# A change to a kernel

A Trainium2 kernel in raw Bass. Each change is traced through the code before it is run; then its result is given, and at the end why.

## The inputs

From the reference program:

~~~python
kernel_name = 'mk_recurrent_d1_jaxref_r2_1e5ea2'
~~~

The reference program's inputs, by name, type and shape:

~~~text
L0_attn_x: float32 [16, 1024, 512]
L0_attn_W_el: float32 [512, 24]
L0_attn_b_el: float32 [24]
L0_attn_W_le: float32 [24, 512]
L0_attn_b_le: float32 [512]
L0_ffn_router_w: float32 [8, 512]
L0_ffn_expert_weights: float32 [8, 512, 512]
~~~

## The kernel

This version passes the check below. Parts that the changes do not touch are left out, as marked.

~~~python
import math
from contextlib import ExitStack
import numpy as np
import concourse.bass as bass
from concourse import mybir
F32 = mybir.dt.float32
F16 = mybir.dt.float16
I32 = mybir.dt.int32
BF16 = mybir.dt.bfloat16
ALU = mybir.AluOpType
ACT = mybir.ActivationFunctionType
AXX = mybir.AxisListType.X
RMAX = bass.bass_isa.ReduceOp.max
P = 128
HALVES = 2
GOLAY_N, GOLAY_R = 24, 12
XS = 1024.0
CS = 16384.0
WS = 16384.0
EPS = 1e-5
INFO_W = 64
GT = 4
U = 4
BLOCKS = (2, 4, 8, 16, 32)
def fourier_constants(E):
    H = E // 2
    n = np.arange(H)
# ... lines 28 to 37 left out
    C = E // P
# ... lines 39 to 45 left out
def pair_path(NE):
    path = []
    for head in (0, *range(NE - 1, 1, -1)):
        path += [(head, b) for b in range(1, NE if head == 0 else head)]
    return path
def routing_constants(NE, cap, TB):
# ... lines 52 to 58 left out
    carry = np.tile(np.arange(TB) > 0, len(path))
# ... lines 60 to 64 left out
def build(nc, x_in, W_el, b_el, W_le, b_le, router_w, experts, consts, out):
    B, S, E = x_in.shape
    NE = experts.shape[0]
    N = B * S
    T = N // P
    C = E // P
    H = E // 2
    CH = H // P
    Q = H // 2
    TB = U * GT
    R = T // TB
    assert R == NE and Q == P
    NL = NE + GOLAY_N
    LH = 2
    NQ = NE * (NE - 1) // 2
    PATH = pair_path(NE)
    EXPERT_ORDER = (*range(1, NE), 0)
    DIFF_AT = (6, 1, 3, 4, 5, 0, 2, 7)
    LOW_AT = {1: 4, 2: 5, 3: 6, 9: 7}
    FIRST_TOKEN = (R - 1) * P * TB - 1
    NX = NQ
    NT = NX + T
    assert NX % U == 0 and T % U == 0 and T == P
    XR = NX // U
    MR = NT // U
    TROWS = NQ * T + 2 * P
    FILLS = 3
# ... lines 92 to 94 left out
    info_dram = nc.dram_tensor("token_info", (N, INFO_W), F32, kind="Internal").ap()
    info_tiles = info_dram.rearrange("(i k p q) w -> p i k (q w)", p=P, k=U, q=GT)
    pair_tokens = nc.dram_tensor("pair_tokens", (TROWS, P), I32, kind="Internal").ap()
    pair_slots = pair_tokens.rearrange("r (c o) -> (r c) o", o=1)
    extra_dram = nc.dram_tensor("extra_sums", (NX, P, E), F32, kind="Internal").ap()
    ctx = ExitStack()
    with ctx:
        def sb(name, shape, dt=F32):
            return ctx.enter_context(nc.sbuf_tensor(name, shape, dt))
        def sem(name):
            return ctx.enter_context(nc.semaphore(name))
# ... lines 106 to 110 left out
        CW = NE + 4 * NQ + NQ * TB + P + 2 + NQ + P
# ... lines 112 to 121 left out
        avg = sb("avg", [P, P])
        norm2 = sb("norm2", [P, NE])
        norm_all = sb("norm_all", [P, NE])
        wscale = sb("wscale", [P, NE, 2])
        unscale = sb("unscale", [P, NE])
        bel = sb("bel", [P, GOLAY_N])
        info = sb("info", [P, TB, INFO_W])
        lat = sb("lat", [P, NL, TB])
        latT = sb("latT", [P, 2, GT * P])
        st6 = sb("st6", [P, TB, 6])
        dev = sb("dev", [P, 4, TB])
        mean2 = sb("mean2", [P, 2, TB])
        rt1 = sb("rt1", [P, 4, TB])
        minus2r = sb("minus2r", [P, TB])
        rsc = sb("rsc", [P, 5, NE, TB])
        rsm = sb("rsm", [P, 15, TB])
        bits = sb("bits", [P, GOLAY_N, TB], F16)
# ... lines 139 to 171 left out
        inf2 = sb("inf2", [P, U, INFO_W])
        psum = ctx.enter_context(nc.psum_tensor("banks", [P, 8, 512], F32))
# ... lines 174 to 213 left out
        (m1, m2, _, _, zs, d2, e2, p1, p2, den, w1, w2, nlow, nhigh, slotf) = (rsm[:, i] for i in range(15))
        oh12, ux12 = marks[:, 2:4], rsc[:, 3:5]
        p12, w12 = (rsm[:, i:i + 2] for i in (7, 10))
        tokTl = latT[:, 0, 2 * P:3 * P]
        tokTf = latT[:, 0, 0:2 * P].rearrange("p (h t) -> p h t", h=2)
        to_tile = latT[:, 1, 0:2 * NT].rearrange("p (h t) -> p h t", h=2)
        onehot = xT4[:, :, :, :].rearrange("p b c n -> p (b c n)")[:, 0:T * 2 * NE].rearrange(
            "p (t s e) -> p t s e", s=2, e=NE)
        info_bits = info[:, :, 16:64].bitcast(BF16).rearrange("p t (g c) -> p t g c", g=3)
        def two(t, i):
            return t[:, i:i + 2 * E].rearrange("p (s e) -> p s e", s=2)
        def two16(t, i):
            return t[:, i:i + E].bitcast(F16).rearrange("p (s e) -> p s e", s=2)
        x2 = xb[:, 0:U * E].rearrange("p (s e) -> p s e", s=U)
        raw2, uv2, o2, ysb2, s2, sg2 = (two(xb, U * E + 2 * E * i) for i in range(6))
        yp2 = raw2[:, :, H:E]
        z2, t2, g2 = (two(arena, 2 * E * i) for i in range(3))
        NB = 2 * C + 1
        HB = NB * P // 2
# ... lines 233 to 237 left out
        bits2 = [t[:, 2 * E:2 * E + 96].bitcast(BF16) for t in parts[0:2]]
# ... lines 239 to 250 left out
        v["mv"] = v["mv"].rearrange("p (r k) -> p r k", r=2)
        def sems(names):
            return [sem(x) for x in names.split()]
        ld_x01, ld_cst, ld_small, ld_router = sems("ld_x01 ld_cst ld_small ld_router")
# ... lines 255 to 262 left out
        norm_ready, norm_red, norm_root, wsc_ready, wpm_ready, whi_ready, wsum_ready, wlo_ready = sems(
            "norm_ready norm_red norm_root wsc_ready wpm_ready whi_ready wsum_ready wlo_ready")
        sort_init, iota_ready = sems("sort_init iota_ready")
        t1_done, t1_copied, mm1_done, latT_copied, back_done, lat_copied = sems(
            "t1_done t1_copied mm1_done latT_copied back_done lat_copied")
        stats_ready, aggr_ready, var_ready, sd_ready, newton, rstd_ready = sems(
            "stats_ready aggr_ready var_ready sd_ready newton rstd_ready")
        route_a, route_c, route_d, dx_ready, exp_ready, corr_ready, bits_copied = sems(
            "route_a route_c route_d dx_ready exp_ready corr_ready bits_copied")
        pairs_ready, rank_mm, slot_ready, info_ready, info_stored = sems(
            "pairs_ready rank_mm slot_ready info_ready info_stored")
        scattered = [sem(f"scattered{b}") for b in range(2)]
        o_seen = sem("o_seen")
        last_marks, last_mm = sems("last_marks last_mm")
        wdiff_ready, wadd_ready = sems("wdiff_ready wadd_ready")
        rows_ready, rows_loaded, rows_float, exps_mm, toks_mm, diag_ready, spread_mm, tiles_ready = sems(
            "rows_ready rows_loaded rows_float exps_mm toks_mm diag_ready spread_mm tiles_ready")
        ld_x2 = [sem(f"ld_x2_{i}") for i in range(U)]
        ld_e = [sem(f"ld_e{i}") for i in range(U)]
        stored = [sem(f"stored{i}") for i in range(2)]
# ... lines 283 to 289 left out
        bits_in, pad_ready, e_done, t_ready, z_ready, g_ready, y_done, y_copied, s_ready, sg_ready, o_ready = sems(
            "bits_in pad_ready e_done t_ready z_ready g_ready y_done y_copied s_ready sg_ready o_ready")
        yp_ready = sem("yp_ready")
        TURN = (0, 1, 3, 5)
        NORM_ROOT_AT = (R - 2, U - 1)
        block = ctx.enter_context(nc.Block())
        def after(eng, s, v):
            if isinstance(v, int) and v <= 0:
                return
            eng.wait_ge(s, v)
        def rounds(step):
            for i in range(R):
                for k in range(U):
                    step(i, k, last=(i == R - 1))
        def turned_early(i, k):
            return i == 0 and k == 0
        def main_rounds(eng, step):
            for k in range(U):
                step(XR, k)
            with eng.Fori(XR + 1, MR - 1) as i:
                for k in range(U):
                    step(i, k)
            for k in range(U):
                step(MR - 1, k, last=True)
        def first_main(i):
            return isinstance(i, int) and i == XR
        def extra(i):
            return isinstance(i, int) and i < XR
        def ring(i, k):
            return (i * U + k) % 4 if extra(i) else k % 2
        def turns_before(i, k):
            return 16 * ((i - XR) * (U // 2) + k // 2)
        def parts_free(eng, i, k):
            if extra(i) or (first_main(i) and k < 2):
                after(eng, uvT_done, i * U + k - 3)
            else:
                eng.wait_ge(turned[k % 2], turns_before(i, k))
        def at(i, k, ahead):
            return i + (k + ahead) // U, (k + ahead) % U
        @block.sync
        def _(sp):
            def load(i, k):
                after(sp, t1_done, GT * ((i - 1) * U + k + 1))
                after(sp, stats_ready, (i - 1) * U + k + 1)
                sp.dma_start(xbuf[:, k], x_tiles[:, i, k]).then_inc(ld_x[k], 16)
            def load_expert(e):
                if e == LH:
                    sp.wait_ge(pool_halves, 1)
                after(sp, wpm_ready, e - LH)
                after(sp, norm_ready, e - LH + 1)
                sp.dma_start(raw[:, e % LH], experts[e].rearrange("(c p) o -> p c o", p=P)).then_inc(ld_w[e % LH], 16)
# ... lines 341 to 348 left out
            for g in range(3):
                sp.dma_start(wle[32 * g:32 * g + GOLAY_N, :], W_le).then_inc(ld_small, 16)
                sp.dma_start(wle[32 * g + GOLAY_N:32 * g + GOLAY_N + 1, :], b_le.rearrange("(a e) -> a e", a=1)).then_inc(ld_small, 16)
            load_expert(0)
            load_expert(1)
# ... lines 354 to 370 left out
            def turn_main(i, k):
                m, b = (i - XR) * U + k, k % 2
                sp.wait_ge(split_ready, i * U + k + 1)
                sp.sem_inc(split_seen, 1)
                sp.wait_ge(bits_in, m + 1)
                sp.sem_inc(bits_seen, 1)
                if first_main(i) and k < 2:
                    sp.wait_ge(x_done, NX - 4 + k + 1)
                else:
                    sp.wait_ge(y_done, m - 1)
                sp.sem_inc(y_seen, 1)
                sp.dma_start_transpose(facing[b], parts[b]).then_inc(turned[b], 16)
            def extra_sum(i, k):
                m = (i - XR) * U + k
                if not first_main(i):
                    sp.wait_ge(t_ready, m - U + 1)
                    sp.sem_inc(sum_seen, 1)
                which = sp.value_load(tile_exp[0:1, 2, bass.ds(m, 1)], min_val=0, max_val=NX - 1)
                sp.dma_start(ebuf[:, k], extra_dram[bass.ds(which, 1)].rearrange("o p e -> p (o e)")).then_inc(ld_e[k], 16)
            def step(i, k, last=False):
                if not (last and k + 2 >= U):
                    turn_main(*at(i, k, 2))
                    extra_sum(*at(i, k, 2))
# ... lines 394 to 405 left out
        def _(pool):
            G = nc.gpsimd
            n = [0]
            def link(ins):
                n[0] += 1
                ins.then_inc(pch, 1)
                pool.wait_ge(pch, n[0])
# ... lines 413 to 420 left out
            G.tensor_copy(ident_b[:, :], ident[:, :])
            G.tensor_copy(ident_h[:, :], ident[:, :]).then_inc(ident_ready, 1)
            def token_ids(i, buf):
                G.iota(tok[:, buf, :], pattern=[[P * GT, U], [1, GT]], base=i * P * TB - FIRST_TOKEN,
                       channel_multiplier=GT).then_inc(iota_ready, 1)
            token_ids(R - 1, 1)
            link(G.memset(info[:, :, :], 0.0))
            G.memset(info_bits[:, :, :, GOLAY_N:GOLAY_N + 1], 1.0).then_inc(info_init, 1)
            def halves(e):
                w = raw[:, e % LH]
                pool.wait_ge(ld_w[e % LH], 16 * (e // LH + 1))
                G.tensor_tensor(diff[:, DIFF_AT[e]], w[:, 0:CH], w[:, CH:C], ALU.subtract).then_inc(wdiff_ready, 1)
                pool.wait_ge(wdiff_ready, 1)
                pool.wait_ge(norm_ready, e + 1)
                G.tensor_tensor(w[:, 0:CH], w[:, 0:CH], w[:, CH:C], ALU.add).then_inc(wadd_ready, 1)
                pool.wait_ge(wadd_ready, 1)
                G.tensor_tensor(quart[:, e, 0], w[:, 0], w[:, 1], ALU.add)
                G.tensor_tensor(quart[:, e, 1], w[:, 0], w[:, 1], ALU.subtract).then_inc(pool_halves, 1)
            def scatter(i, buf):
                after(pool, scattered[buf], 16 * TB * (i // 2))
                token_ids(i, buf)
                pool.wait_ge(iota_ready, i + 2)
                pool.wait_ge(slot_ready, i + 1)
                for t in range(TB):
                    pool.indirect_dma_start(
                        out=pair_slots, out_offset=bass.IndirectOffsetOnAxis(ap=slot[:, buf, t:t + 1], axis=0),
                        in_=tok[:, buf, t:t + 1], in_offset=None).then_inc(scattered[buf], 16)
# ... lines 448 to 452 left out
            for b in range(2):
                pool.wait_ge(scattered[b], 16 * TB * (R // 2 - b))
            pool.wait_ge(rows_ready, 1)
            for h in range(2):
                pool.indirect_dma_start(out=tokT[:, h], out_offset=None, in_=pair_tokens,
                                        in_offset=bass.IndirectOffsetOnAxis(ap=trow[:, h:h + 1], axis=1)).then_inc(rows_loaded, 16)
            pool.wait_ge(info_stored, 16 * R)
            def gather(k):
                tokens = bass.IndirectOffsetOnAxis(ap=gidx[:, k:k + 1], axis=0)
                pool.indirect_dma_start(out=x2[:, k], out_offset=None, in_=x_rows, in_offset=tokens,
                                        bounds_check=N - 1, oob_is_err=False).then_inc(ld_x2[k], 16)
                pool.indirect_dma_start(out=inf2[:, k], out_offset=None, in_=info_dram, in_offset=tokens,
                                        bounds_check=N - 1, oob_is_err=False).then_inc(ld_x2[k], 16)
            def scatter_out(k):
                pool.indirect_dma_start(out=out_rows, out_offset=bass.IndirectOffsetOnAxis(ap=sidx[:, k:k + 1], axis=0),
                                        in_=o2[:, k % 2], in_offset=None,
                                        bounds_check=N - 1, oob_is_err=False).then_inc(stored[k % 2], 16)
            def extra_coef(n):
                k = n % U
                pool.wait_ge(ld_x2[k], 32 * (n // U + 1))
                after(pool, x_scaled, n - U + 1)
                c = 8 + PATH[n][1]
                G.tensor_tensor(cab[:, k, 0:1], inf2[:, k, c:c + 1], tq[:, 7, n:n + 1], ALU.mult).then_inc(coef_ready, 1)
            def main_coef(i, k):
                m = (i - XR) * U + k
                pool.wait_ge(ld_x2[k], 32 * (i + 1))
                if not (first_main(i) and k < 2):
                    pool.wait_ge(coef_sum, m - 1)
                G.tensor_tensor(ctmp[:, k % 2], onehot[:, bass.ds(m, 1)].rearrange("p o s e -> p (o s) e"),
                                inf2[:, k, 8:8 + NE].unsqueeze(1).broadcast_to([P, 2, NE]), ALU.mult).then_inc(coef_mul, 1)
            def extra_prepare(n):
                if n + 1 < NX:
                    extra_coef(n + 1)
                pool.wait_ge(gidx_ready, n + U + 1)
                pool.wait_ge(split_ready, n + 1)
                pool.wait_ge(coef_ready, n + 1)
                gather(n % U)
            def step(i, k, last=False):
                m, j, b = (i - XR) * U + k, i * U + k, k % 2
                pool.wait_ge(sg_ready, m + 1)
                if not (first_main(i) and k < 2):
                    pool.wait_ge(stored[b], 16 * ((i - XR) * (U // 2) + k // 2))
                G.tensor_tensor(o2[:, b], sg2[:, b], x2[:, k], ALU.add).then_inc(o_ready, 1)
                if not (last and k + 2 >= U):
                    main_coef(*at(i, k, 2))
                pool.wait_ge(sidx_ready, m + 1)
                if not last:
                    pool.wait_ge(gidx_ready, j + U + 1)
                pool.wait_ge(o_ready, m + 1)
                pool.sem_inc(o_seen, 1)
                if not last:
                    gather(k)
                scatter_out(k)
# ... lines 506 to 519 left out
        def _(act):
            def turn_copy(i, k, q):
                t = (i * U + k) * GT + q
                act.wait_ge(t1_done, t + 1)
                if q == 0:
                    after(act, mm1_done, i * U + k - 1)
                nc.scalar.activation(xT4[:, k % 2, :, q * P:(q + 1) * P], psum[:, TURN[q]].rearrange("p (c n) -> p c n", c=C),
                                     ACT.Copy).then_inc(t1_copied, 1)
            def norm(e):
                act.wait_ge(ld_w[e % LH], 16 * (e // LH + 1))
                nc.scalar.activation(w_lo[:, e].bitcast(BF16), raw[:, e % LH], ACT.Square,
                                     accum_out=norm2[:, e:e + 1]).then_inc(norm_ready, 1)
# ... lines 532 to 555 left out
            nc.scalar.activation(wcat[:, :, 0:NE], psum[:, 4, H:H + C * NE].rearrange("p (c n) -> p c n", c=C),
                                 ACT.Copy, scale=-0.5).then_inc(m_copied, 1)
            norm(1)
            def high(e):
                nc.scalar.activation(w_hi[:, e, 0:CH], quart[:, e], ACT.Copy, scale=wscale[:, e, 1:2])
                nc.scalar.activation(w_hi[:, e, CH:C], diff[:, DIFF_AT[e]], ACT.Copy, scale=wscale[:, e, 0:1]).then_inc(whi_ready, 1)
            def latT_copy(i, k):
                g = i * U + k
                act.wait_ge(mm1_done, g + 1)
                after(act, back_done, g - 1)
                nc.scalar.activation(latT[:, k % 2], psum[:, 2], ACT.Copy).then_inc(latT_copied, 1)
            def exps(n):
                act.wait_ge(dx_ready, n + 1)
                nc.scalar.activation(ex, dl, ACT.Exp)
                nc.scalar.activation(e2, d2, ACT.Exp).then_inc(exp_ready, 1)
            def bits_copy(n):
                act.wait_ge(corr_ready, n + 1)
                after(act, info_stored, 16 * n)
                for c in range(3):
                    last = nc.scalar.activation(info_bits[:, :, c, 0:GOLAY_N], bits.rearrange("p n t -> p t n"), ACT.Copy)
                last.then_inc(bits_copied, 1)
            def info_store(n):
                act.wait_ge(info_ready, n + 1)
                act.wait_ge(bits_copied, n + 1)
                act.dma_start(info_tiles[:, n], info[:, :, :].rearrange("p (k q) w -> p k (q w)", k=U)).then_inc(info_stored, 16)
            NORM_AT = {(0, 2): 2, (1, 0): 3, (2, 0): 4, (3, 0): 5, (4, 0): 6, (5, 0): 7}
            def step1(i, k, last):
                ahead = not (last and k + 1 >= U)
                if ahead and not turned_early(i, k):
                    turn_copy(*at(i, k, 1), 0)
                    turn_copy(*at(i, k, 1), 1)
                latT_copy(i, k)
                if ahead and not turned_early(i, k):
                    turn_copy(*at(i, k, 1), 2)
                    turn_copy(*at(i, k, 1), 3)
                if i >= 2 and k == 0:
                    info_store(i - 2)
                if (i, k) in NORM_AT:
                    norm(NORM_AT[i, k])
                if i >= 1 and k == 1:
                    exps(i - 1)
                if k == 2:
                    act.wait_ge(var_ready, i + 1)
                    nc.scalar.activation(rt1[:, 1], rt1[:, 0], ACT.Sqrt).then_inc(sd_ready, 1)
                    if i >= 1:
                        bits_copy(i - 1)
                if (i, k) == NORM_ROOT_AT:
                    act.wait_ge(norm_red, 1)
                    nc.scalar.activation(norm_all[:, :], psum[:, 2, 0:NE], ACT.Sqrt, scale=float(E)).then_inc(norm_root, 1)
            act.wait_ge(info_init, 1)
            rounds(step1)
            info_store(R - 2)
# ... lines 608 to 613 left out
            for e in EXPERT_ORDER:
                high(e)
            def bits_part(i, k):
                b = k % 2
                act.wait_ge(ld_x2[k], 32 * (i + 1))
                parts_free(act, i, k)
                nc.scalar.activation(bits2[b], inf2[:, k, 16:64].bitcast(BF16), ACT.Copy).then_inc(bits_in, 1)
            def gather_index(i, k):
                nc.scalar.activation(gidx[:, k:k + 1], tile_tok[:, bass.ds(i * U + k, 1)], ACT.Copy).then_inc(gidx_ready, 1)
            def high_part(i, k):
                n, b = i * U + k, k % 2
                act.wait_ge(uv_ready, n + 1)
                parts_free(act, i, k)
                nc.scalar.activation(hi4[ring(i, k)], uv2[:, b], ACT.Copy, scale=inf2[:, k, 1:2]).then_inc(hi_ready, 1)
            def turned_copy(n):
                act.wait_ge(uvT_done, n + 1)
                after(act, x_done, n - 3)
                nc.scalar.activation(hl4[n % 4], psum[:, n % 2].bitcast(F16).rearrange("p (v c n) -> p v c n", v=2, c=C),
                                     ACT.Copy).then_inc(hl_ready, 1)
            def extra_step(n):
                k, b = n % U, n % 2
# ... lines 635 to 644 left out
                after(act, acc_ready, n - 1)
                nc.scalar.activation(t2[:, b], psum[:, 4 + k], ACT.Copy, scale=cab[:, k, 0:1]).then_inc(x_scaled, 1)
            def step(i, k, last=False):
                m, b = (i - XR) * U + k, k % 2
                if not (last and k + 2 >= U):
                    high_part(*at(i, k, 2))
                act.wait_ge(y_done, m + 1)
                if not (first_main(i) and k < 2):
                    act.wait_ge(s_ready, m - 1)
                nc.scalar.activation(ysb2[:, b, Q:E], psum[:, 2 + b, Q:E], ACT.Copy, scale=1.0 / (XS * CS)).then_inc(y_copied, 1)
                act.wait_ge(z_ready, m + 1)
                if not (first_main(i) and k < 2):
                    act.wait_ge(sg_ready, m - 1)
                nc.scalar.activation(g2[:, b], z2[:, b], ACT.Silu, bias=inf2[:, k, 2:3]).then_inc(g_ready, 1)
                if not (last and k + 2 >= U):
                    bits_part(*at(i, k, 2))
                if not first_main(i):
                    act.wait_ge(stored[b], 16 * ((i - XR - 1) * (U // 2) + k // 2 + 1))
                nc.scalar.activation(sidx[:, k:k + 1], tile_tok[:, bass.ds(i * U + k, 1)], ACT.Copy).then_inc(sidx_ready, 1)
                if not last:
                    gather_index(i + 1, k)
# ... lines 666 to 679 left out
        def _(dve):
            n = [0]
            def link(ins):
                n[0] += 1
                ins.then_inc(dch, 1)
                dve.wait_ge(dch, n[0])
            def chain(s, base):
                c = [0]
                def link_in(ins, beside=None):
                    c[0] += 1
                    ins.then_inc(s, 1)
                    if beside:
                        beside()
                    dve.wait_ge(s, base + c[0])
                return link_in
            V = nc.vector
# ... lines 696 to 785 left out
            def scales():
                dve.wait_ge(norm_root, 1)
                link(V.tensor_scalar(norm_all[:, :], norm_all[:, :], 1e-18, None, ALU.max))
                link(V.reciprocal(wscale[:, :, 0], norm_all[:, :]))
                V.tensor_scalar(unscale[:, :], norm_all[:, :], 0.5 / (XS * WS), None, ALU.mult)
                V.tensor_scalar(wscale[:, :, 1], wscale[:, :, 0], WS / 2, None, ALU.mult)
                link(V.tensor_scalar(wscale[:, :, 0], wscale[:, :, 0], WS, None, ALU.mult))
                dve.sem_inc(wsc_ready, 1)
            def low_sums(n):
                e = EXPERT_ORDER[n]
                dve.wait_ge(whi_ready, n + 1)
                V.scalar_tensor_tensor(w_lo[:, e, 0:CH], quart[:, e], wscale[:, e, 1:2], w_hi[:, e, 0:CH], ALU.mult,
                                       ALU.subtract).then_inc(wsum_ready, 1)
            def low_differences(n):
                e = EXPERT_ORDER[n]
                dve.wait_ge(wsum_ready, n + 1)
                V.scalar_tensor_tensor(w_lo[:, e, CH:C], diff[:, DIFF_AT[e]], wscale[:, e, 0:1], w_hi[:, e, CH:C], ALU.mult,
                                       ALU.subtract).then_inc(wlo_ready, 1)
            def low_parts(n):
                if n + 1 < NE:
                    low_sums(n + 1)
                low_differences(n)
            def stat(i, k, q):
                if q == 0:
                    dve.wait_ge(ld_x[k], 16 * (i + 1))
                ins = V.bn_stats(st6[:, k * GT + q], xbuf[:, k, q])
                if q == GT - 1:
                    ins.then_inc(stats_ready, 1)
            def deviations(i):
                dve.wait_ge(stats_ready, U * (i + 1))
                mean_e, sq_e, mean_o, sq_o = (st6[:, :, c] for c in (1, 2, 4, 5))
                V.tensor_tensor(dev[:, 0], mean_e, mean_o, ALU.subtract)
                V.scalar_tensor_tensor(dev[:, 1], sq_e, E * EPS, sq_o, ALU.add, ALU.add)
                V.tensor_tensor(mean2[:, i % 2], mean_e, mean_o, ALU.add).then_inc(aggr_ready, 1)
                dve.wait_ge(aggr_ready, 2 * i + 1)
                V.scalar_tensor_tensor(dev[:, 3], dev[:, 0], 0.25, dev[:, 0], ALU.mult, ALU.mult).then_inc(aggr_ready, 1)
                dve.wait_ge(aggr_ready, 2 * i + 2)
                V.scalar_tensor_tensor(rt1[:, 0], dev[:, 1], 1.0 / E, dev[:, 3], ALU.mult, ALU.add).then_inc(var_ready, 1)
            NONE = [None] * (U - 1) * GT
            def newton_steps(i):
                ve, sd, r0, rt = (rt1[:, c] for c in range(4))
                def first():
                    dve.wait_ge(sd_ready, i + 1)
                    V.reciprocal(r0, sd).then_inc(newton, 1)
                def square():
                    dve.wait_ge(newton, 3 * i + 1)
                    V.tensor_tensor(rt, r0, r0, ALU.mult).then_inc(newton, 1)
                def product():
                    dve.wait_ge(newton, 3 * i + 2)
                    V.tensor_tensor(rt, rt, ve, ALU.mult).then_inc(newton, 1)
                def final():
                    dve.wait_ge(newton, 3 * i + 3)
                    V.scalar_tensor_tensor(minus2r[:, :], rt, 3.0, r0, ALU.subtract, ALU.mult).then_inc(rstd_ready, 1)
                return [first, square, product, final, None]
            def over(a):
                return a.rearrange("p n t -> p t n")
            def each(a, m):
                return a.unsqueeze(1).broadcast_to([P, m, TB])
            def along(a, m):
                return a.unsqueeze(2).broadcast_to([P, m, TB])
            def tiles_of(i, k):
                return [lambda q=q: stat(i, k, q) for q in range(GT)]
            def choose(n, beside=NONE):
                lk = chain(route_a, 11 * n)
                dve.wait_ge(rstd_ready, n + 1)
                dve.wait_ge(back_done, U * (n + 1))
                V.tensor_tensor(lat[:, :, :], psum[:, 4, 0:TB * NL].rearrange("p (t n) -> p n t", n=NL), each(minus2r[:, :], NL),
                                ALU.mult).then_inc(lat_copied, 1)
                dve.wait_ge(lat_copied, n + 1)
                after(dve, bits_copied, n)
                V.tensor_tensor(bits[:, :, :], lat[:, NE:NL], along(bel[:, :], GOLAY_N), ALU.is_gt)
                lk(V.tensor_reduce(m1, over(lg), AXX, ALU.max), beside[0])
                V.tensor_reduce(rsm[:, 12:14], bits.rearrange("p (h n) t -> p h t n", h=2), AXX, ALU.add)
                lk(V.tensor_tensor(dl, lg, each(m1, NE), ALU.subtract), beside[1])
                V.scalar_tensor_tensor(fix, nlow, 4.0, nhigh, ALU.mult, ALU.add)
                lk(V.scalar_tensor_tensor(sc, dl, 0.0, along(ramp_h[:, :], NE), ALU.is_equal, ALU.mult), beside[2])
                V.tensor_scalar(fix, fix, 3.0, None, ALU.is_le)
                lk(V.tensor_reduce(mx1, over(sc), AXX, ALU.max), beside[3])
                V.tensor_tensor(fixadd[:, :, :], bits[:, GOLAY_R:], each(fix, GOLAY_R), ALU.mult)
                lk(V.tensor_tensor(oh1, sc, each(mx1, NE), ALU.is_equal), beside[4])
                V.tensor_tensor(bits[:, 0:GOLAY_R], bits[:, 0:GOLAY_R], fixadd[:, :, :], ALU.add).then_inc(corr_ready, 1)
                lk(V.scalar_tensor_tensor(l2, oh1, -3e38, dl, ALU.mult, ALU.add), beside[5])
                V.tensor_reduce(d2, over(l2), AXX, ALU.max).then_inc(dx_ready, 1)
                if beside[6]:
                    beside[6]()
                dve.wait_ge(dx_ready, n + 1)
                lk(V.tensor_tensor(eq, l2, each(d2, NE), ALU.is_equal), beside[7])
                lk(V.tensor_tensor(sc, eq, along(ramp_h[:, :], NE), ALU.mult), beside[8])
                lk(V.tensor_reduce(mx2, over(sc), AXX, ALU.max), beside[9])
                V.tensor_tensor(oh2, sc, each(mx2, NE), ALU.is_equal)
                V.tensor_tensor(kmin, mx1, mx2, ALU.min)
                lk(V.tensor_tensor(kmax, mx1, mx2, ALU.max), beside[10])
                lk(V.scalar_tensor_tensor(kmax, kmax, float(NE), kmin, ALU.mult, ALU.add), beside[11])
                V.tensor_tensor(pairs[:, :, :], each(kmax, NQ), along(key_h[:, :], NQ), ALU.is_equal).then_inc(pairs_ready, 1)
            def weigh(n, beside=NONE):
                lk = chain(route_c, 7 * n)
                dve.wait_ge(exp_ready, n + 1)
                V.tensor_reduce(zs, over(ex), AXX, ALU.add)
                after(dve, info_stored, 16 * n)
                V.tensor_scalar(info[:, :, 0], mean2[:, n % 2], 2.0, None, ALU.mult)
                lk(V.tensor_scalar(info[:, :, 1], minus2r[:, :], -0.5 * XS, None, ALU.mult), beside[0])
                lk(V.reciprocal(p1, zs), beside[1])
                lk(V.tensor_tensor(p2, e2, p1, ALU.mult), beside[2])
                lk(V.scalar_tensor_tensor(den, p1, 1e-6, p2, ALU.add, ALU.add), beside[3])
                lk(V.reciprocal(den, den))
                lk(V.tensor_tensor(w12, p12, each(den, 2), ALU.mult))
                V.tensor_tensor(p12, p12, w12, ALU.mult)
                lk(V.tensor_tensor(ux12, oh12, w12.unsqueeze(2).broadcast_to([P, 2, NE, TB]), ALU.mult))
                V.tensor_tensor(info[:, :, 2], p1, p2, ALU.add)
                V.tensor_tensor(info[:, :, 8:8 + NE].rearrange("p t e -> p e t"), ux12[:, 0], ux12[:, 1],
                                ALU.add).then_inc(info_ready, 1)
            def place(n, buf, earlier, beside=NONE):
                lk = chain(route_d, 5 * n)
                totals = psum[:, 7, 0:NQ * TB].rearrange("p (q t) -> p q t", q=NQ)
                within = psum[:, 6, 0:NQ * TB].rearrange("p (q t) -> p q t", q=NQ)
                dve.wait_ge(rank_mm, n + 1)
                lk(V.tensor_tensor(totals[:, :, 0], totals[:, :, 0], used[:, :], ALU.add), beside[0])
                lk(V.tensor_tensor_scan(ranks.rearrange("p q t -> p (q t)"), carry_c, psum[:, 7, 0:NQ * TB], 0.0,
                                        ALU.mult, ALU.add), beside[1])
                V.tensor_copy(used[:, :], ranks[:, :, TB - 1])
                lk(V.tensor_tensor(slots[:, :, :], within, ranks[:, :, :], ALU.add), beside[2])
                lk(V.tensor_tensor(slots[:, :, :], slots[:, :, :], pairs[:, :, :], ALU.mult), beside[3])
                lk(V.tensor_reduce(slotf, over(slots), AXX, ALU.add))
                after(dve, scattered[buf], 16 * TB * earlier)
                V.tensor_copy(slot[:, buf, :], slotf).then_inc(slot_ready, 1)
            def halves(e):
                w = raw[:, e % LH]
                dve.wait_ge(ld_w[e % LH], 16 * (e // LH + 1))
                link(V.tensor_tensor(diff[:, DIFF_AT[e]], w[:, 0:CH], w[:, CH:C], ALU.subtract))
                dve.wait_ge(norm_ready, e + 1)
                link(V.tensor_tensor(w[:, 0:CH], w[:, 0:CH], w[:, CH:C], ALU.add))
                V.tensor_tensor(quart[:, e, 0], w[:, 0], w[:, 1], ALU.add)
                V.tensor_tensor(quart[:, e, 1], w[:, 0], w[:, 1], ALU.subtract).then_inc(wpm_ready, 1)
            def step1(i, k, last):
                following = NONE if last else tiles_of(i + 1, 0)
                if i >= 1 and k == 0:
                    choose(i - 1, beside=tiles_of(i, 1) + tiles_of(i, 2) + tiles_of(i, 3))
                if (i, k) == (R - 1, 1):
                    scales()
                if k == 1:
                    if i == 0:
                        for tile in tiles_of(i, 1) + tiles_of(i, 2) + tiles_of(i, 3):
                            tile()
                    deviations(i)
                    if i + 2 < NE:
                        halves(i + 2 if i else 1)
                if i >= 1 and k == 2:
                    place(i - 1, (i - 1) % 2, (i - 1) // 2, beside=following)
                if k == 3:
                    if i >= 1:
                        weigh(i - 1, beside=newton_steps(i))
                    else:
                        for step in following:
                            step()
                        halves(2)
                        for step in newton_steps(i)[0:4]:
                            step()
            dve.wait_ge(sort_init, 1)
            dve.wait_ge(info_init, 1)
            for tile in tiles_of(0, 0):
                tile()
            rounds(step1)
            choose(R - 1)
            weigh(R - 1)
            count, end, start, tile_of, base, within, before, live, again, seen, newest, settled = (tq[:, c] for c in range(12))
# ... lines 951 to 955 left out
            V.tensor_tensor(seen, used[:, :], region_c, ALU.subtract)
            dve.wait_ge(rank_mm, R)
            link(V.tensor_reduce(newest, totals, AXX, ALU.add))
            link(V.tensor_tensor(count, seen, newest, ALU.add))
# ... lines 960 to 1036 left out
            def marks_alike():
                dve.wait_ge(exps_mm, 1)
                V.tensor_copy(tile_exp[:, :, :], psum[0:1, 2, 0:3 * P].rearrange("o (v t) -> o v t", v=3)).then_inc(tiles_ready, 1)
                dve.wait_ge(spread_mm, 1)
                V.tensor_tensor(onehot, psum[:, 3, 0:2 * P].rearrange("p (s t) -> p t s", s=2).unsqueeze(3).broadcast_to([P, T, 2, NE]),
                                iota_c[:, 0:NE].unsqueeze(1).unsqueeze(1).broadcast_to([P, T, 2, NE]),
                                ALU.is_equal).then_inc(marks_ready, 1)
            def marks_scaled():
                dve.wait_ge(marks_ready, 1)
                V.tensor_tensor(onehot, onehot, unscale[:, :].unsqueeze(1).unsqueeze(1).broadcast_to([P, T, 2, NE]),
                                ALU.mult).then_inc(marks_ready, 1)
# ... lines 1048 to 1058 left out
            def low_part(i, k):
                n, b = i * U + k, k % 2
                dve.wait_ge(hi_ready, n + 1)
                parts_free(dve, i, k)
                V.scalar_tensor_tensor(lo4[ring(i, k)], uv2[:, b], inf2[:, k, 1:2], hi4[ring(i, k)], ALU.mult,
                                       ALU.subtract).then_inc(split_ready, 1)
            def main_coef(i, k):
                m = (i - XR) * U + k
                dve.wait_ge(coef_mul, m + 1)
                if first_main(i):
                    dve.wait_ge(x_scaled, NX - U + k + 1)
                V.tensor_reduce(cab[:, k], ctmp[:, k % 2], AXX, ALU.add).then_inc(coef_sum, 1)
            def extra_step(n):
# ... lines 1072 to 1082 left out
                if n + 1 >= NX:
                    main_coef(*at(n // U, n % U, 1))
            def step(i, k, last=False):
                m, b = (i - XR) * U + k, k % 2
                early = first_main(i) and k < 2
                if early:
                    halves_of(*at(i, k, 2))
                    low_part(*at(i, k, 2))
                dve.wait_ge(ld_e[k], 16 * (i - XR + 1))
                dve.wait_ge(coef_sum, m + 1)
                dve.wait_ge(e_done, 2 * m + 1)
                V.scalar_tensor_tensor(t2[:, b], psum[:, 4 + b], cab[:, k, 0:1], ebuf[:, k], ALU.mult,
                                       ALU.add).then_inc(t_ready, 1)
                ahead = not (last and k + 2 >= U) and not early
                if ahead:
                    halves_of(*at(i, k, 2))
                dve.wait_ge(e_done, 2 * m + 2)
                if not (first_main(i) and k < 2):
                    dve.wait_ge(g_ready, m - 1)
                dve.wait_ge(t_ready, m + 1)
                V.scalar_tensor_tensor(z2[:, b], psum[:, 6 + b], cab[:, k, 1:2], t2[:, b], ALU.mult,
                                       ALU.add).then_inc(z_ready, 1)
                if ahead:
                    low_part(*at(i, k, 2))
                if not (last and k + 1 >= U):
                    main_coef(*at(i, k, 1))
                dve.wait_ge(y_copied, m + 1)
                for part, sign in enumerate((ALU.add, ALU.subtract)):
                    ins = V.scalar_tensor_tensor(yp2[:, b, part * Q:(part + 1) * Q], psum[:, 2 + b, 0:Q], 1.0 / (XS * CS),
                                                 ysb2[:, b, Q:H], ALU.mult, sign)
                ins.then_inc(yp_ready, 1)
                dve.wait_ge(yp_ready, m + 1)
                for part, sign in enumerate((ALU.add, ALU.subtract)):
                    ins = V.tensor_tensor(s2[:, b, part * H:(part + 1) * H], yp2[:, b, 0:H], ysb2[:, b, H:E], sign)
                ins.then_inc(s_ready, 1)
                if not (first_main(i) and k < 2):
                    dve.wait_ge(o_ready, m - 1)
                dve.wait_ge(g_ready, m + 1)
                dve.wait_ge(s_ready, m + 1)
                V.tensor_tensor(sg2[:, b], s2[:, b], g2[:, b], ALU.mult).then_inc(sg_ready, 1)
# ... lines 1123 to 1140 left out
        def _(pe):
# ... lines 1142 to 1147 left out
            def turn(i, k, q):
                t = (i * U + k) * GT + q
                if q == 0:
                    pe.wait_ge(ld_x[k], 16 * (i + 1))
                after(pe, t1_copied, t - GT + 1)
                for c in range(C):
                    last = nc.tensor.transpose(psum[:, TURN[q], c * P:(c + 1) * P], xbuf[:, k, q, c * P:(c + 1) * P], ident[:, :])
                last.then_inc(t1_done, 1)
# ... lines 1156 to 1181 left out
            def logits(i, k):
                g = i * U + k
                pe.wait_ge(t1_copied, GT * (g + 1))
                after(pe, latT_copied, g)
                for c in range(C):
                    last = mm(psum[:, 2], wcat[:, c], xT4[:, k % 2, c], start=(c == 0), stop=(c == C - 1))
                last.then_inc(mm1_done, 1)
            def turn_back(i, k):
                pe.wait_ge(latT_copied, i * U + k + 1)
                after(pe, lat_copied, i)
                for q in range(GT):
                    t = k * GT + q
                    last = nc.tensor.transpose(psum[:, 4, t * NL:(t + 1) * NL], latT[0:NL, k % 2, q * P:(q + 1) * P],
                                               ident[0:NL, 0:NL])
                last.then_inc(back_done, 1)
            def rank(n):
                pe.wait_ge(pairs_ready, n + 1)
                onehot = pairs.rearrange("p q t -> p (q t)")
                mm(psum[:, 6, 0:NQ * TB], nbefore[:, :], onehot, start=True, stop=True)
                mm(psum[:, 7, 0:NQ * TB], ones[:, :], onehot, start=True, stop=True).then_inc(rank_mm, 1)
            def step1(i, k, last):
                ahead = not (last and k + 1 >= U)
                nxt = at(i, k, 1)
                if ahead and not turned_early(i, k):
                    turn(*nxt, 0)
                    turn(*nxt, 1)
                logits(i, k)
                if i >= 1 and k == 2:
                    rank(i - 1)
                if ahead and not turned_early(i, k):
                    turn(*nxt, 2)
                    turn(*nxt, 3)
                turn_back(i, k)
                if (i, k) == NORM_ROOT_AT:
                    pe.wait_ge(norm_ready, NE)
                    mm(psum[:, 2, 0:NE], avg[:, :], norm2[:, :], start=True, stop=True).then_inc(norm_red, 1)
                    pe.wait_ge(norm_root, 1)
# ... lines 1219 to 1245 left out
            def turn_extra(n):
                pe.wait_ge(split_ready, n + 1)
                after(pe, hl_ready, n - 1)
                facing_bank = psum[:, n % 2].bitcast(F16).rearrange("p (v c n) -> p v c n", v=2, c=C)
                for v_, part in enumerate((hi4[n % 4], lo4[n % 4])):
                    for c in range(C):
                        last = nc.tensor.transpose(facing_bank[:, v_, c], part[:, c * P:(c + 1) * P], ident_h[:, :])
                last.then_inc(uvT_done, 1)
            def extra_step(n):
                k = n % U
                if n + 1 < NX:
                    turn_extra(n + 1)
                after(pe, x_scaled, n - U + 1)
                pe.wait_ge(hl_ready, n + 1)
                pe.wait_ge(wlo_ready, min(n + 1, NE - 1))
                expert(psum[:, 4 + k], k, PATH[n][1]).then_inc(x_done, 1)
            def step(i, k, last=False):
                m, b = (i - XR) * U + k, k % 2
                which = [pe.value_load(tile_exp[0:1, c, bass.ds(m, 1)], min_val=0, max_val=NE - 1) for c in range(2)]
                hi, lo = hl4[b][:, 0], hl4[b][:, 1]
                if first_main(i) and k < 2:
                    pe.wait_ge(x_scaled, NX - U + k + 1)
                else:
                    pe.wait_ge(t_ready, m - 1)
                pe.wait_ge(turned[b], turns_before(i, k) + 16)
                expert(psum[:, 4 + b], b, which[0]).then_inc(e_done, 1)
                if first_main(i) and k < 2:
                    pe.wait_ge(x_scaled, NX - U + k + 3)
                else:
                    pe.wait_ge(z_ready, m - 1)
                expert(psum[:, 6 + b], b, which[1]).then_inc(e_done, 1)
                if not (first_main(i) and k < 2):
                    pe.wait_ge(s_ready, m - 1)
                yb = psum[:, 2 + b]
                mm(yb, bT2[b], wle3[:, :], start=True, stop=False)
                for c in range(C):
                    if c < 2:
                        ys, fh, fl = yb[:, c * Q:(c + 1) * Q], cq_hi[:, c], cq_lo[:, c]
                    else:
                        ys, fh, fl = yb[:, H:E], c_hi[:, c - 2], c_lo[:, c - 2]
                    mm(ys, hi[:, c], fh, start=False, stop=False)
                    mm(ys, hi[:, c], fl, start=False, stop=False)
                    end = mm(ys, lo[:, c], fh, start=False, stop=(c == C - 1))
                end.then_inc(y_done, 1)
# ... lines 1290 to 1296 left out
_INS = ["L0_attn_x", "L0_attn_W_el", "L0_attn_b_el", "L0_attn_W_le", "L0_attn_b_le", "L0_ffn_router_w",
        "L0_ffn_expert_weights"]
def kernel(**inputs):
# ... lines 1300 to 1303 left out
    for name in _INS:
        a = np.ascontiguousarray(inputs[name])
        arrays[f"in_{name}"] = a
        args.append(nc.dram_tensor(f"in_{name}", a.shape, mybir.dt.from_np(a.dtype), kind="ExternalInput").ap())
# ... lines 1308 to 1312 left out
    args.append(nc.dram_tensor("in_consts", table.shape, F32, kind="ExternalInput").ap())
    args.append(nc.dram_tensor("out_0", shape, F32, kind="ExternalOutput").ap())
# ... lines 1315 to 1318 left out
~~~

## The check

Each version is built for the chip and then run in the instruction-level simulator with its race detector on. The run must end, and the outputs must be finite and agree with the reference within bounds. A version can fail by a data race, a semaphore race, a deadlock, NaN or inf, wrong values, a read of memory that it has not written, or a refusal by the build. The simulator fills memory that was never written with NaN and refuses most reads of bytes that still belong to an earlier tile. The race detector takes semaphore waits and drains, with what follows from them, as order. Queue order serves between TensorE's matmuls and transposes, except in the row-tile case below; on another engine it does not order a compute instruction's write after an earlier compute instruction's read, whatever the distance. It also counts as data races, when nothing orders them, two engines on one PSUM bank and 32-partition quadrant, reads included; two matmuls from different row tiles of one tiling mode into one bank and quadrant; and two Pool instructions in which different Q7 cores both read or both write the same 16 partitions, the cores being counted from each operand's start partition. A wait on an engine's compute instruction covers its earlier compute instructions. Most reads of SBUF or PSUM bytes last written under another tensor's name are refused, padding included.

## Change 1, to the kernel above

~~~diff
--- before.py
+++ after.py
@@ -18,7 +18,7 @@
 CS = 16384.0
 WS = 16384.0
 EPS = 1e-5
-INFO_W = 64
+INFO_W = 32
 GT = 4
 U = 4
 BLOCKS = (2, 4, 8, 16, 32)
@@ -125,7 +125,7 @@
         wscale = sb("wscale", [P, NE, 2])
         unscale = sb("unscale", [P, NE])
         bel = sb("bel", [P, GOLAY_N])
-        info = sb("info", [P, TB, INFO_W])
+        info = sb("info", [P, 2, TB, INFO_W])
         lat = sb("lat", [P, NL, TB])
         latT = sb("latT", [P, 2, GT * P])
         st6 = sb("st6", [P, TB, 6])
@@ -219,7 +219,7 @@
         to_tile = latT[:, 1, 0:2 * NT].rearrange("p (h t) -> p h t", h=2)
         onehot = xT4[:, :, :, :].rearrange("p b c n -> p (b c n)")[:, 0:T * 2 * NE].rearrange(
             "p (t s e) -> p t s e", s=2, e=NE)
-        info_bits = info[:, :, 16:64].bitcast(BF16).rearrange("p t (g c) -> p t g c", g=3)
+        info_bits = info[:, :, :, 16:INFO_W].bitcast(BF16)
         def two(t, i):
             return t[:, i:i + 2 * E].rearrange("p (s e) -> p s e", s=2)
         def two16(t, i):
@@ -424,7 +424,7 @@
                 G.iota(tok[:, buf, :], pattern=[[P * GT, U], [1, GT]], base=i * P * TB - FIRST_TOKEN,
                        channel_multiplier=GT).then_inc(iota_ready, 1)
             token_ids(R - 1, 1)
-            link(G.memset(info[:, :, :], 0.0))
+            link(G.memset(info[:, :, :, :], 0.0))
             G.memset(info_bits[:, :, :, GOLAY_N:GOLAY_N + 1], 1.0).then_inc(info_init, 1)
             def halves(e):
                 w = raw[:, e % LH]
@@ -570,14 +570,13 @@
                 nc.scalar.activation(e2, d2, ACT.Exp).then_inc(exp_ready, 1)
             def bits_copy(n):
                 act.wait_ge(corr_ready, n + 1)
-                after(act, info_stored, 16 * n)
-                for c in range(3):
-                    last = nc.scalar.activation(info_bits[:, :, c, 0:GOLAY_N], bits.rearrange("p n t -> p t n"), ACT.Copy)
-                last.then_inc(bits_copied, 1)
+                after(act, info_stored, 16 * (n - 1))
+                nc.scalar.activation(info_bits[:, n % 2, :, 0:GOLAY_N], bits.rearrange("p n t -> p t n"),
+                                     ACT.Copy).then_inc(bits_copied, 1)
             def info_store(n):
                 act.wait_ge(info_ready, n + 1)
                 act.wait_ge(bits_copied, n + 1)
-                act.dma_start(info_tiles[:, n], info[:, :, :].rearrange("p (k q) w -> p k (q w)", k=U)).then_inc(info_stored, 16)
+                act.dma_start(info_tiles[:, n], info[:, n % 2].rearrange("p (k q) w -> p k (q w)", k=U)).then_inc(info_stored, 16)
             NORM_AT = {(0, 2): 2, (1, 0): 3, (2, 0): 4, (3, 0): 5, (4, 0): 6, (5, 0): 7}
             def step1(i, k, last):
                 ahead = not (last and k + 1 >= U)
@@ -594,11 +593,11 @@
                     norm(NORM_AT[i, k])
                 if i >= 1 and k == 1:
                     exps(i - 1)
-                if k == 2:
+                if i >= 1 and k == 2:
+                    bits_copy(i - 1)
+                if k == 3:
                     act.wait_ge(var_ready, i + 1)
                     nc.scalar.activation(rt1[:, 1], rt1[:, 0], ACT.Sqrt).then_inc(sd_ready, 1)
-                    if i >= 1:
-                        bits_copy(i - 1)
                 if (i, k) == NORM_ROOT_AT:
                     act.wait_ge(norm_red, 1)
                     nc.scalar.activation(norm_all[:, :], psum[:, 2, 0:NE], ACT.Sqrt, scale=float(E)).then_inc(norm_root, 1)
@@ -617,7 +616,8 @@
                 b = k % 2
                 act.wait_ge(ld_x2[k], 32 * (i + 1))
                 parts_free(act, i, k)
-                nc.scalar.activation(bits2[b], inf2[:, k, 16:64].bitcast(BF16), ACT.Copy).then_inc(bits_in, 1)
+                nc.scalar.activation(bits2[b].rearrange("p (g c) -> p g c", g=3),
+                                     inf2[:, k, 16:INFO_W].bitcast(BF16).unsqueeze(1).broadcast_to([P, 3, 32]), ACT.Copy).then_inc(bits_in, 1)
             def gather_index(i, k):
                 nc.scalar.activation(gidx[:, k:k + 1], tile_tok[:, bass.ds(i * U + k, 1)], ACT.Copy).then_inc(gidx_ready, 1)
             def high_part(i, k):
@@ -836,7 +836,7 @@
                 def final():
                     dve.wait_ge(newton, 3 * i + 3)
                     V.scalar_tensor_tensor(minus2r[:, :], rt, 3.0, r0, ALU.subtract, ALU.mult).then_inc(rstd_ready, 1)
-                return [first, square, product, final, None]
+                return [first, square, product, final]
             def over(a):
                 return a.rearrange("p n t -> p t n")
             def each(a, m):
@@ -881,18 +881,18 @@
                 lk = chain(route_c, 7 * n)
                 dve.wait_ge(exp_ready, n + 1)
                 V.tensor_reduce(zs, over(ex), AXX, ALU.add)
-                after(dve, info_stored, 16 * n)
-                V.tensor_scalar(info[:, :, 0], mean2[:, n % 2], 2.0, None, ALU.mult)
-                lk(V.tensor_scalar(info[:, :, 1], minus2r[:, :], -0.5 * XS, None, ALU.mult), beside[0])
+                after(dve, info_stored, 16 * (n - 1))
+                V.tensor_scalar(info[:, n % 2, :, 0], mean2[:, n % 2], 2.0, None, ALU.mult)
+                lk(V.tensor_scalar(info[:, n % 2, :, 1], minus2r[:, :], -0.5 * XS, None, ALU.mult), beside[0])
                 lk(V.reciprocal(p1, zs), beside[1])
                 lk(V.tensor_tensor(p2, e2, p1, ALU.mult), beside[2])
                 lk(V.scalar_tensor_tensor(den, p1, 1e-6, p2, ALU.add, ALU.add), beside[3])
-                lk(V.reciprocal(den, den))
-                lk(V.tensor_tensor(w12, p12, each(den, 2), ALU.mult))
+                lk(V.reciprocal(den, den), beside[4])
+                lk(V.tensor_tensor(w12, p12, each(den, 2), ALU.mult), beside[5])
                 V.tensor_tensor(p12, p12, w12, ALU.mult)
-                lk(V.tensor_tensor(ux12, oh12, w12.unsqueeze(2).broadcast_to([P, 2, NE, TB]), ALU.mult))
-                V.tensor_tensor(info[:, :, 2], p1, p2, ALU.add)
-                V.tensor_tensor(info[:, :, 8:8 + NE].rearrange("p t e -> p e t"), ux12[:, 0], ux12[:, 1],
+                lk(V.tensor_tensor(ux12, oh12, w12.unsqueeze(2).broadcast_to([P, 2, NE, TB]), ALU.mult), beside[6])
+                V.tensor_tensor(info[:, n % 2, :, 2], p1, p2, ALU.add)
+                V.tensor_tensor(info[:, n % 2, :, 8:8 + NE].rearrange("p t e -> p e t"), ux12[:, 0], ux12[:, 1],
                                 ALU.add).then_inc(info_ready, 1)
             def place(n, buf, earlier, beside=NONE):
                 lk = chain(route_d, 5 * n)
@@ -918,28 +918,29 @@
                 V.tensor_tensor(quart[:, e, 1], w[:, 0], w[:, 1], ALU.subtract).then_inc(wpm_ready, 1)
             def step1(i, k, last):
                 following = NONE if last else tiles_of(i + 1, 0)
-                if i >= 1 and k == 0:
-                    choose(i - 1, beside=tiles_of(i, 1) + tiles_of(i, 2) + tiles_of(i, 3))
+                if i == 0:
+                    if k in (1, 2):
+                        for tile in tiles_of(i, k) + (tiles_of(i, 3) if k == 2 else []):
+                            tile()
+                        halves(k)
+                    if k == 3:
+                        deviations(i)
+                        for step in following + newton_steps(i):
+                            step()
+                    return
+                if k == 0:
+                    choose(i - 1, beside=tiles_of(i, 1) + tiles_of(i, 2) + NONE)
                 if (i, k) == (R - 1, 1):
                     scales()
-                if k == 1:
-                    if i == 0:
-                        for tile in tiles_of(i, 1) + tiles_of(i, 2) + tiles_of(i, 3):
-                            tile()
+                if k == 1 and i + 2 < NE:
+                    halves(i + 2)
+                if k == 2:
+                    place(i - 1, (i - 1) % 2, (i - 1) // 2, beside=tiles_of(i, 3))
                     deviations(i)
-                    if i + 2 < NE:
-                        halves(i + 2 if i else 1)
-                if i >= 1 and k == 2:
-                    place(i - 1, (i - 1) % 2, (i - 1) // 2, beside=following)
                 if k == 3:
-                    if i >= 1:
-                        weigh(i - 1, beside=newton_steps(i))
-                    else:
-                        for step in following:
-                            step()
-                        halves(2)
-                        for step in newton_steps(i)[0:4]:
-                            step()
+                    steps = newton_steps(i)
+                    weigh(i - 1, beside=following[0:4] + steps[0:3])
+                    steps[3]()
             dve.wait_ge(sort_init, 1)
             dve.wait_ge(info_init, 1)
             for tile in tiles_of(0, 0):
~~~

### Trace

1. The diff, hunk by hunk:
- `INFO_W` 64→32: `info_dram` rows, `inf2`, `info`.
- `info` becomes `[P, 2, TB, 32]`; `info_bits` loses its three copies and gains a slot.
- Pool memset is 4-D.
- `bits_copy(n)`: one activation into slot `n % 2`; wait on `info_stored` falls from 16n to 16(n-1). `info_store(n)` reads slot `n % 2`.
- ACT `step1`: `bits_copy` stays at k=2, the Sqrt moves to k=3.
- `bits_part`: the 32 bf16 are broadcast three times into `bits2`.
- `newton_steps` returns four entries; `weigh(n)` writes slot `n % 2`, waits 16(n-1), uses `beside[0..6]`.
- DVE `step1`: stats, deviations and halves are reordered.

2. Row layout. Floats 0..2, 8..15, and 16..31 hold 32 bf16: bits 0..23, the 1.0 at index 24, zeros above. `bits2[b]` is 96 bf16, split g=3, c=32; the source is `[P, 3, 32]`. Group g starts at 32g, as do the `wle[32 * g:...]` rows. `info` stays 2·16·32·4 = 4096 bytes per partition. The memset precedes the ones through `link`, and `info_init` is awaited by ACT and DVE. Both slots are therefore initialised before any store.

3. Store shape. `info_tiles[:, n]` is p, k=4, (q w)=128; the source `info[:, n % 2]` rearranges to the same. Shapes agree. A step-0 source on a ScalarE read is an ordinary free-dim pattern on dims after dim 0.

4. DVE round 0. k=1: tiles (0,1), `halves(1)`; k=2: tiles (0,2), (0,3), `halves(2)`; k=3: `deviations(0)`, tiles (1,0), newton. `deviations(0)` needs `stats_ready` 4, and by then the four groups are issued. `halves(2)` needs `norm_ready` 3, from ACT `norm(2)` at (0,2). The Sqrt that needs `var_ready` 1 is now at ACT (0,3), after that norm. Had the Sqrt stayed at k=2, it would have preceded `norm(2)` and made a cycle; the move to k=3 removes it. The position of `load_expert(2)` among the left-out SP lines is not visible, and is not guessed at.

5. DVE round i≥1. `choose` uses `beside[0..11]` of 8 tiles plus 12 None. `place` uses indices 0..3, tiles (i,3). `deviations(i)` follows with `stats_ready` 4(i+1). `weigh(i-1)` gets following[0:4] plus three newton steps, seven entries for indices 0..6, and `steps[3]()` comes after. On the last round `following` is NONE, 12 entries, so the slice is still four long. `route_c` gets 7 increments per call, matching 7n.

6. Does `final` overwrite `minus2r` before `weigh` reads it? The reader `info[..., 1]` is in the first `lk`, whose wait `route_c >= 7n+1` passes before `steps[3]()`. Closed. `st6` slots for (i+1,0) are rewritten after the `aggr_ready` wait in `deviations(i)`, which covers the earlier reads of `st6`. `mean2` uses the other parity.

7. Does `weigh`'s `first` stall for ever on `sd_ready` i+1? ACT at (i,3) first needs the turn copies of (i+1,0), whose load needs `stats_ready` 4i+1, met by tile (i,0) of the previous round. It also needs `corr_ready`, signalled in `choose`. PE `turn_back` needs `lat_copied` i, also from `choose`. No cycle in the printed lines.

8. The relaxed waits on `info_stored`. ACT order: `info_store(i-2)` at (i,0), `bits_copy(i-1)` at (i,2). For n = 1, `bits_copy(1)` at (2,2) waits 0, which `after` drops. Slot 1 has never been stored, so nothing is needed there. For n = 2, `bits_copy(2)` at (3,2) waits `info_stored >= 16`, meant to say that store 0 has finished reading slot 0.

9. Which increments are possible at that point? Store 0 was issued at (2,0) and store 1 at (3,0), both before the wait. Question: was store 0 known complete before store 1 was issued? `info_store(1)` waits `info_ready` 2 and `bits_copied` 2. `weigh(1)` waits `info_stored` 0, and `bits_copy(1)` waits 0. No printed wait on the way asks for 16. Both DMAs are therefore in flight on one semaphore.

10. The Trainium skill's DMA page says each of up to 16 engines adds 1 as it finishes, completion is not FIFO per issuing engine, and two in-flight DMAs sharing a semaphore can pass a wait for the earlier one with increments of the later. So 16 can be reached by a mix of stores 0 and 1, or by store 1 alone. The shared ACT queue closes nothing.

11. Middle trip, n=4: `bits_copy(4)` at (5,2) waits 48; stores 0..3 are issued. Store 3 needed `weigh(3)`, which waited only 32, so stores 2 and 3 can both be pending. The ambiguity repeats. `weigh(2)` on DVE has the same wait of 16, with store 1 possibly in flight.

12. Comparison with the former form: `bits_copy(n)` waited 16n with exactly n stores issued, a full total. Every value then had one meaning. The final Pool wait of 16·R is still a total and sound. `scattered[b]` and `stored[b]` are split by parity, whereas `info_stored` is not, although `info` now has two slots.

13. Consequence: the wait can be met by different increments, a semaphore race. Underneath it lies a possible overwrite of slot 0 while store 0 reads it, which is a data race reached only through the same defective wait.

14. Weighing: layout, shapes, operands and the new order hold on the printed lines. The one fault is the single `info_stored` with two stores outstanding, met at `bits_copy(2)` or `weigh(2)`. The race is structural in the dependence graph and does not need unlucky timing to be seen by the detector. The forecast is a semaphore race, with the data race on `info` second.

Verdict before the run: it fails with a semaphore race (chance of passing: 7 in 100).

### Result

The version failed with a semaphore race.

~~~text
SemaphoreRace: Activation (I-1857) waits for semaphore $167 info_stored >= 16, which can be met by Activation (I-1765) (incremented it to 16) and also by Activation (I-1825) (incremented it to 32): on hardware the wait may pass after either.
~~~

## Trying a fix

Step 9 found it: I-1857 is the wait in `bits_copy(2)` for 16; I-1765 is store 0 and I-1825 store 1. The repair must order each store's increment after the earlier one's; a wait in `info_store` also cures `weigh` and keeps both slots.

~~~diff
--- before.py
+++ after.py
@@ -577,4 +577,5 @@
                 act.wait_ge(info_ready, n + 1)
                 act.wait_ge(bits_copied, n + 1)
+                after(act, info_stored, 16 * n)
                 act.dma_start(info_tiles[:, n], info[:, n % 2].rearrange("p (k q) w -> p k (q w)", k=U)).then_inc(info_stored, 16)
             NORM_AT = {(0, 2): 2, (1, 0): 3, (2, 0): 4, (3, 0): 5, (4, 0): 6, (5, 0): 7}
~~~

Store n is issued only after stores 0 to n-1 have reached 16n, so at most one is pending on `info_stored`. Its increment follows those counted by the 16(n-1) waits in `bits_copy(n)` and `weigh(n)`. The Pool total of 16R stands. The added wait depends only on an already issued store, so it closes no cycle. The remaining risk is a hidden fault in the reordered rounds or left-out lines; their printed dependences hold. Chance of passing: 88 in 100.

The patched version passed the check.

The pass confirms that the added wait removes the semaphore race; the patched version was not run on a chip. It cures the fault with more order than needed: stores from different slots can no longer overlap, and ACT waits where only the slot's next writer need wait. The two slots and relaxed writers stay. "The repair must order each store's increment" is too strong: one semaphore per slot would also do.

## Why change 1 failed

The deciding rule is in the Trainium skill's DMA page: completion is not FIFO per issuing engine, so a count shared by two DMAs in flight, short of their total, does not say which has landed. Before the change, each writer of `info` waited for the full total, which left no second store in flight.

On a chip, harm is possible: slot 0 could be overwritten while store 0 still reads it (not run).

The trace in hindsight. Steps 8 to 10 decided it.

Step 4 is false where it says that, had the Sqrt stayed at k=2, "it would have preceded `norm(2)` and made a cycle". In ACT `step1` the line `norm(NORM_AT[i, k])` stands before the `if k == 2:` block, so `norm(2)` is issued first and that cycle does not exist.

The recounted numbers agree: 4096 bytes, seven `route_c` links, 48 and 32 in step 11. Step 4 left the position of SP's `load_expert(2)` open because its lines are left out. The patched version's pass settles that the layout and reordering pass the check, since it keeps them.

To carry over. When a buffer that DMAs store from gains slots and its waits are relaxed, check whether a store that a wait does not count can be in flight beside one that it counts, on the same semaphore. If so, give each slot its own semaphore and its own count, or order the uncounted store after the wait or after the full count of the stores that the wait counts.
